# A change to a kernel

A Trainium2 kernel in Tile for eight cores. Each change is traced through the code before it is run; then its result is given, and at the end why.

## The inputs

From the reference program:

~~~python
kernel_name = 'mk_decoder_postln_d1_seqx_r8_51a411'
~~~

The reference program's inputs, by name, type and shape, before any split over the cores:

~~~text
x: bfloat16 [4, 256, 256]
ctx_512: bfloat16 [4, 256, 64]
L0_attn_Wq: bfloat16 [256, 256]
L0_attn_Wk: bfloat16 [256, 64]
L0_attn_Wv: bfloat16 [256, 64]
L0_attn_Wo: bfloat16 [256, 256]
L0_xattn_W0: bfloat16 [8, 64, 32]
L0_xattn_a_self0: bfloat16 [8, 32]
L0_xattn_a_neigh0: bfloat16 [8, 32]
L0_xattn_b0: bfloat16 [8, 32]
L0_xattn_W1: bfloat16 [8, 256, 32]
L0_xattn_a_self1: bfloat16 [8, 32]
L0_xattn_a_neigh1: bfloat16 [8, 32]
L0_xattn_b1: bfloat16 [8, 32]
L0_ffn_gate_w: bfloat16 [256, 8]
L0_ffn_gate_b: bfloat16 [8]
L0_ffn_w1: bfloat16 [8, 256, 1024]
L0_ffn_b1: bfloat16 [8, 1024]
L0_ffn_w2: bfloat16 [8, 1024, 256]
L0_ffn_b2: bfloat16 [8, 256]
~~~

## The kernel

This version passes the check below. Parts that the changes do not touch are left out, as marked.

~~~python
import numpy as np
import concourse.bass as bass
from concourse import mybir
from concourse.kernels.custom_comms.operand import DstId, remote_transfer
from concourse.libnrt import PhysicalAddress, get_dma_mask_from_physical, logical_to_physical_core_id
BF = mybir.dt.bfloat16
F32 = mybir.dt.float32
F32R = mybir.dt.float32r
U32 = mybir.dt.uint32
I32 = mybir.dt.int32
ACT = mybir.ActivationFunctionType
ALU = mybir.AluOpType
AX = mybir.AxisListType
ENG = mybir.EngineType
G8 = [list(range(8))]
ISQ = float(1.0 / np.sqrt(np.float32(8.0)))
# ... lines 17 to 21 left out
def _tables():
# ... lines 23 to 27 left out
    ck, sk = cos.T[pair], sin.T[pair] * sign[:, None]
    rope = np.concatenate([ck, sk], 1)
    row = np.arange(128)
    maskj = (((row % 32) // 8)[:, None] == np.arange(4)[None, :]).astype(np.float32)
    iota = np.broadcast_to(np.arange(8, dtype=np.float32)[None], (128, 8))
    heads = ((row // 8)[:, None] == (row // 8)[None, :]).astype(np.float32)
    misc = np.concatenate([maskj, iota, heads], 1)
    causal, bias = [], []
    for r in range(2):
        causal.append((row[:, None] <= (2 * np.arange(64) + r)[None, :]).astype(np.float32))
        bias.append(np.where(np.arange(256)[None, :] <= (2 * row + r)[:, None], 0.0, -1.0e30).astype(np.float32))
    sel = np.zeros((8, 8, 128), np.float32)
    for h in range(8):
        sel[h, h] = 1.0
    c = np.ascontiguousarray
    return c(rope), c(misc), c(np.stack(causal)), c(np.stack(bias)), sel.reshape(8, 1024)
def _route(arm, rank, sender=None):
    def phys_of(r):
        return logical_to_physical_core_id(arm.logical - arm.logical % 8 + r, arm.node_id_4, trn_type="TRN2")
    phys = phys_of(rank)
    mask = get_dma_mask_from_physical(arm.pa.phys if sender is None else phys_of(sender), phys)
    pa = PhysicalAddress.from_phys(phys)
    return DstId(rid=pa.rid, pnc=pa.pnc), [e for e in range(16) if mask >> e & 1]
def _mask(engines):
    return sum(1 << e for e in engines)
def kernel(tc, ins, outs):
    nc = tc.nc
    out = outs[0]
    rope_np, misc_np, causal_np, bias_np, sel_np = _tables()
    rope_t = nc.inline_tensor(rope_np, name="tab_rope")
    misc_t = nc.inline_tensor(misc_np, name="tab_misc")
    causal_t = nc.inline_tensor(causal_np, name="tab_causal")
    bias_t = nc.inline_tensor(bias_np, name="tab_bias")
    sel_t = nc.inline_tensor(sel_np, name="tab_sel")
# ... lines 62 to 76 stand in the diff
        nc.scalar.dma_start(out=wkk[:], in_=ins["L0_attn_Wk"].rearrange("(k p) n -> p k n", p=128))
        wq = sb.tile([128, 2, 256], BF, name="wq")
        nc.scalar.dma_start(out=wq[:], in_=ins["L0_attn_Wq"].rearrange("(k p) n -> p k n", p=128))
        rope = sb.tile([128, 2, 256], F32, name="rope")
        nc.sync.dma_start(out=rope[:], in_=rope_t[:, :].rearrange("p (s n) -> p s n", s=2))
        misc = sb.tile([128, misc_np.shape[1]], F32, name="misc")
        nc.scalar.dma_start(out=misc[:], in_=misc_t[:, :])
        maskj = misc[:, 0:4]
        iota8 = misc[:, 4:12]
        heads = misc[:, 12:140]
        wv = sb.tile([128, 2, 64], BF, name="wv")
        nc.scalar.dma_start(out=wv[:], in_=ins["L0_attn_Wv"].rearrange("(k p) n -> p k n", p=128))
        pe_par = nc.tensor.snap(nc.tensor.partition_id() % 2)
        dve_par = nc.vector.snap(nc.vector.partition_id() % 2)
        dve_opar = nc.vector.snap(1 - dve_par)
        sp_par = nc.sync.snap(nc.sync.partition_id() % 2)
        sp_opar = nc.sync.snap(1 - sp_par)
        cmask = sb.tile([128, 64], F32, name="cmask")
        nc.sync.dma_start(out=cmask[:], in_=causal_t[bass.ds(sp_par, 1), :, :].rearrange("a p f -> (a p) f"))
        ctx = sb.tile([128, 2, 64], BF, name="ctx")
        ctx_src = ins["ctx_512"][0].rearrange("(i two) d -> i two d", two=2)
        nc.sync.dma_start(out=ctx[:, 0, :], in_=ctx_src[:, bass.ds(sp_par, 1), :])
        nc.sync.dma_start(out=ctx[:, 1, :], in_=ctx_src[:, bass.ds(sp_opar, 1), :])
        w0 = sb.tile([64, 8, 32], BF, name="w0")
        nc.sync.dma_start(out=w0[:], in_=ins["L0_xattn_W0"].rearrange("h f o -> f h o"))
        def bload(key, rows, n):
            t = sb.tile([rows, n], BF, name="bc_" + key)
            ap = ins[key][:]
            if len(ins[key].shape) == 2:
                ap = ap.rearrange("h o -> (h o)")
            nc.sync.dma_start(out=t[:], in_=ap.rearrange("(a n) -> a n", a=1).broadcast_to([rows, n]))
            return t
        as0 = bload("L0_xattn_a_self0", 64, 256)
        an0 = bload("L0_xattn_a_neigh0", 64, 256)
        b0r = bload("L0_xattn_b0", 1, 256)
        xq = sb.tile([128, 256], BF, name="xq")
        nc.sync.dma_start(out=xq[:], in_=ins["x"][0].rearrange("(i two) d -> i two d", two=2)[:, bass.ds(sp_par, 1), :])
        selr = sb.tile([8, 8, 128], F32R, name="selr")
        nc.sync.dma_start(out=selr[:].bitcast(F32), in_=sel_t[:, :].rearrange("k (h n) -> k h n", h=8))
        wo = sb.tile([64, 4, 256], BF, name="wo")
        wo_src = ins["L0_attn_Wo"].rearrange("(g j d) n -> j g d n", g=8, j=4)
        for j in range(4):
            nc.sync.dma_start(out=wo[:, j, :], in_=wo_src[j])
        w1g = sb.tile([128, 2, 8, 32], BF, name="w1g")
        for k in range(2):
            nc.sync.dma_start(out=w1g[:, k], in_=ins["L0_xattn_W1"][:, 128 * k:128 * k + 128, :].rearrange("h f o -> f h o"))
        as1 = bload("L0_xattn_a_self1", 128, 256)
        an1 = bload("L0_xattn_a_neigh1", 128, 256)
        b1r = bload("L0_xattn_b1", 1, 256)
        gb = bload("L0_ffn_gate_b", 128, 8)
        gw = sb.tile([128, 2, 8], BF, name="gw")
        nc.sync.dma_start(out=gw[:], in_=ins["L0_ffn_gate_w"].rearrange("(k p) e -> p k e", p=128))
        fb1 = sb.tile([64, 128], BF, name="fb1")
        nc.sync.dma_start(out=fb1[:], in_=ins["L0_ffn_b1"].rearrange("e (b p) -> (e b) p", p=128))
        fb2 = sb.tile([8, 256], BF, name="fb2")
        nc.sync.dma_start(out=fb2[:], in_=ins["L0_ffn_b2"][:, :])
        cbias = sb.tile([128, 256], F32, name="cbias")
        nc.sync.dma_start(out=cbias[:], in_=bias_t[bass.ds(sp_par, 1), :, :].rearrange("a p f -> (a p) f"))
        fw1 = sb.tile([128, 8, 2, 1024], BF, name="fw1")
        fw2 = sb.tile([128, 8, 8, 256], BF, name="fw2")
# ... lines 137 to 147 stand in the diff
        nc.gpsimd.memset(vdiag[:, :, :, 64:72].bitcast(F32), 1.0)
        eps_t = sb.tile([128, 1], F32, name="eps_t")
        nc.gpsimd.memset(eps_t[:], 1e-5)
        ones_r = sb.tile([1, 128], BF, name="ones_r")
# ... lines 152 to 171 stand in the diff
            for t in range(2):
                nc.tensor.transpose(tp[:, 128 * t:128 * t + 128], x_sb[:, t, 128 * k:128 * k + 128], ident[:])
            if k == 0:
                nc.vector.tensor_copy(xT[:, k, :], tp[:])
            else:
                nc.scalar.copy(xT[:, k, :], tp[:])
        xTo = xT[:].rearrange("p k (i two) -> p k two i", two=2)
        rope_own = rope[:].rearrange("p s (i two) -> p s two i", two=2)
# ... lines 180 to 215 stand in the diff
                rows = slice(32 * gi, 32 * gi + 32)
                if t == 0:
                    nc.tensor.matmul(sc[:], lhsT=kT[rows, b, 0:128], rhs=qbd[rows, b].rearrange("p j q -> p (j q)"), start=True, stop=True, tile_position=(32 * gi, 0))
# ... lines 219 to 251 stand in the diff
        nc.vector.tensor_scalar(okf[:], bdp[:, 0:2], float(np.float32(60.0 / ISQ)), None, op0=ALU.is_le)
        okp = mmt("okp")
# ... lines 254 to 322 stand in the diff
            for g in range(8):
                rows = slice(32 * (g % 4), 32 * (g % 4) + 32)
                for j in range(4):
                    h = 4 * g + j
                    fsc = mmt("fsc")
                    nc.tensor.matmul(fsc[:, 0:256], lhsT=qbd[rows, g // 4, j, :], rhs=kT[rows, g // 4, :], start=True, stop=True, tile_position=(32 * (g % 4), 0))
                    fs = wk.tile([128, 256], F32, name="fs", tag="pt1", bufs=6)
                    nc.vector.tensor_tensor(fs[:], fsc[:, 0:256], cbias[:], op=ALU.add)
                    fm = wk.tile([128, 1], F32, name="fm", bufs=2)
                    nc.vector.tensor_reduce(fm[:], fs[:], axis=AX.X, op=ALU.max)
                    nc.vector.tensor_scalar(fm[:], fm[:], -ISQ, None, op0=ALU.mult)
                    fe = wk.tile([128, 256], F32, name="fe", tag="pt1", bufs=6)
                    nc.scalar.activation(fe[:], fs[:], ACT.Exp, scale=ISQ, bias=fm[:], accum_out=sm[:, h:h + 1])
                    ftp = mmt("ftp")
                    for t in range(2):
                        nc.tensor.transpose(ftp[:, 128 * t:128 * t + 128], fe[:, 128 * t:128 * t + 128], identf[:])
                    fT = wk.tile([128, 2, 128], F32R, name="fT", tag="pt1", bufs=6)
                    nc.vector.tensor_copy(fT[:].rearrange("p t q -> p (t q)"), ftp[:, 0:256])
                    fo = mmt("fo")
                    for t in range(2):
                        nc.tensor.matmul(fo[:, 0:8], lhsT=fT[:, t, :], rhs=vdiag[:, t, g, 0:8], start=(t == 0), stop=(t == 1))
                    nc.vector.tensor_copy(oq[:, g, j, :], fo[:, 0:8])
            nc.vector.reciprocal(sm[:], sm[:])
            oqn = sb.tile([128, 4, 8, 8], F32, name="oqn")
            nc.vector.tensor_tensor(oqn[:].rearrange("p j g d -> p g j d"), oq[:], sm[:].rearrange("p (g j) -> p g j", g=8)[:, :, :, None].broadcast_to([128, 8, 4, 8]), op=ALU.mult)
            for j in range(4):
                fop = mmt("fop")
                nc.tensor.transpose(fop[0:64, 0:128], oqn[:, j].rearrange("p g d -> p (g d)"), identf[:])
                nc.vector.tensor_copy(oT[:, j, :], fop[0:64, 0:128])
# ... lines 352 to 359 stand in the diff
            nc.vector.bn_aggr(mv[:], st[:])
            lv = sb.tile([128, 1], F32, name="lv" + nm)
# ... lines 362 to 403 stand in the diff
                nc.vector.tensor_tensor(z[:], pov[:, :, 0:32], rc[:].broadcast_to([128, 4, 32]), op=ALU.mult)
                mn = sb.tile([128, 128], F32, name=f"mn{l}{half}")
                zf = z[:].rearrange("p h o -> p (h o)")
                nc.vector.tensor_scalar(mn[:], zf, 0.0, None, op0=ALU.min)
                ex = sb.tile([128, 128], F32, name=f"ex{l}{half}")
                nc.scalar.activation(ex[:], mn[:], ACT.Exp)
# ... lines 410 to 440 stand in the diff
                dst, eng = _route(arm, (arm.logical % 8) ^ 1)
                cc.remote_dma_fused([remote_transfer(dst_ids=[dst], dma_engine_mask=_mask(eng[:8]), remote_sem=cc.sems[0].sem, src=t1o[:], dst=t1n[:])])
                cc.remote_dma_fused([remote_transfer(dst_ids=[dst], dma_engine_mask=_mask(eng), remote_sem=cc.sems[1].sem, src=f1o[:], dst=f1n[:])])
# ... lines 444 to 475 stand in the diff
            for q in range(2):
                hp = sct("hp")
                for f in range(4):
                    fb = 4 * q + f
                    for k in range(2):
                        nc.tensor.matmul(hp[:, 128 * f:128 * f + 128], lhsT=fw1[:, e, k, 128 * fb:128 * fb + 128], rhs=x2Tb[:, k, :], start=(k == 0), stop=(k == 1))
                for f in range(4):
                    fb = 4 * q + f
                    nc.scalar.activation(hid[:, fb, :], hp[:, 128 * f:128 * f + 128], ACT.Gelu_apprx_tanh, bias=b1T[:, 8 * e + fb:8 * e + fb + 1])
            hids.append(hid)
        gemm1(0)
        lgp = mmt("lgp")
        for k in range(2):
            nc.tensor.matmul(lgp[:, 0:8], lhsT=x2T[:, k, :], rhs=gwf[:, k, :], start=(k == 0), stop=(k == 1))
        lg = sb.tile([128, 8], F32, name="lg")
        nc.vector.tensor_tensor(lg[:], lgp[:, 0:8], gb[:], op=ALU.add)
        mx8 = sb.tile([128, 8], F32, name="mx8")
        nc.vector.max(mx8[:], lg[:])
        ix8 = sb.tile([128, 8], U32, name="ix8")
        nc.vector.max_index(ix8[:], mx8[:], lg[:])
        ixf = sb.tile([128, 2], F32, name="ixf")
        nc.vector.tensor_copy(ixf[:], ix8[:, 0:2])
        dl = sb.tile([128, 1], F32, name="dl")
        nc.vector.tensor_tensor(dl[:], mx8[:, 0:1], mx8[:, 1:2], op=ALU.subtract)
        th = sb.tile([128, 1], F32, name="th")
        nc.scalar.activation(th[:], dl[:], ACT.Tanh, scale=0.5)
        wt = sb.tile([128, 2], F32, name="wt")
        nc.vector.tensor_scalar(wt[:, 0:1], th[:], 0.5, 0.5, op0=ALU.mult, op1=ALU.add)
        nc.vector.tensor_scalar(wt[:, 1:2], th[:], -0.5, 0.5, op0=ALU.mult, op1=ALU.add)
        oh = sb.tile([128, 2, 8], F32, name="oh")
        for k in range(2):
            nc.vector.tensor_scalar(oh[:, k, :], iota8, ixf[:, k:k + 1], wt[:, k:k + 1], op0=ALU.is_equal, op1=ALU.mult)
        comb = sb.tile([128, 8], F32, name="comb")
        nc.vector.tensor_tensor(comb[:], oh[:, 0, :], oh[:, 1, :], op=ALU.add)
        cbp = mmt("cbp")
        nc.tensor.transpose(cbp[0:8, 0:128], comb[:], identf[:])
        cbT = sb.tile([8, 128], F32R, name="cbT")
        nc.vector.tensor_copy(cbT[:], cbp[0:8, 0:128])
        yb = mmt("yb")
        nc.tensor.matmul(yb[:, 0:256], lhsT=cbT[:], rhs=b2r[:], start=True, stop=True)
        acc = sb.tile([128, 256], F32, name="acc")
        nc.vector.tensor_tensor(acc[:], yb[:, 0:256], x2[:], op=ALU.add)
# ... lines 518 to 528 stand in the diff
        nc.gpsimd.memset(oall[:], 0.0)
        with tc.collective(replica_groups=G8, shared_outs=[oall[:]], sems=1) as cc:
            for arm in tc.SwitchCoreId([ENG.Pool], n=512):
                rank = arm.logical % 8
                dst, eng = _route(arm, 0)
                cc.remote_dma_fused([remote_transfer(dst_ids=[dst], dma_engine_mask=_mask(eng), remote_sem=cc.sems[0].sem, src=ob[:], dst=oall[:, rank, :])])
                if rank == 0:
                    cc.wait_inc(cc.sems[0], sum(len(_route(arm, 0, r)[1]) for r in range(8)), acquire=[oall[:]])
        nc.sync.dma_start(
            out=out.rearrange("b (i two) d -> i b (two d)", two=2),
            in_=oall[:].rearrange("p (b two) d -> p b (two d)", two=2),
        )
~~~

## The check

Each version is built for the chip and then run in the instruction-level simulator with its race detector on. The run must end, and the outputs must be finite and agree with the reference within bounds. A version can fail by a data race, a semaphore race, a deadlock, NaN or inf, wrong values, a read of memory that it has not written, or a refusal by the build. The simulator fills memory that was never written with NaN and refuses most reads of bytes that still belong to an earlier tile. Tile gives a tile its slot at its first write; tiles of one tag take their slots in the order in which the code first writes them, while other ready work may be reordered; a deadlock over slots is found when the kernel is built. The race detector takes semaphore waits and drains, with what follows from them, as order. Queue order serves between TensorE's matmuls and transposes, except in the row-tile case below; on another engine it does not order a compute instruction's write after an earlier compute instruction's read, whatever the distance. It also counts as data races, when nothing orders them, two engines on one PSUM bank and 32-partition quadrant, reads included; two matmuls from different row tiles of one tiling mode into one bank and quadrant; and two Pool instructions in which different Q7 cores both read or both write the same 16 partitions, the cores being counted from each operand's start partition. A wait on an engine's compute instruction covers its earlier compute instructions. Most reads of SBUF or PSUM bytes last written under another tensor's name are refused, padding included.

## Change 1, to the kernel above

~~~diff
--- before.py
+++ after.py
@@ -62,15 +62,27 @@
     with (
         tc.tile_pool(name="sb", bufs=1) as sb,
         tc.tile_pool(name="wk", bufs=3) as wk,
-        tc.tile_pool(name="ps_sc", bufs=5, space=bass.MemoryType.PSUM) as ps_sc,
+        tc.tile_pool(name="ps_sc", bufs=4, space=bass.MemoryType.PSUM) as ps_sc,
         tc.tile_pool(name="ps_mm", bufs=2, space=bass.MemoryType.PSUM) as ps_mm,
-        tc.tile_pool(name="ps_pv", bufs=1, space=bass.MemoryType.PSUM) as ps_pv,
+        tc.tile_pool(name="ps_pv", bufs=2, space=bass.MemoryType.PSUM) as ps_pv,
+        tc.manual_schedule(),
     ):
         def sct(name):
             return ps_sc.tile([128, 512], F32, name=name, tag="sc")
         def mmt(name):
             return ps_mm.tile([128, 512], F32, name=name, tag="mm")
-        nc.scalar.preload_act_table_set("natural_log_exp_and_others")
+        def pvt(name):
+            return ps_pv.tile([128, 512], F32, name=name, tag="pv")
+        wz = sb.tile([128, 512], BF, name="wz")
+        nc.vector.memset(wz[:], 0.0)
+        identf = sb.tile([128, 128], F32, name="identf")
+        nc.gpsimd.memset(identf[:], 0.0)
+        nc.gpsimd.affine_select(out=identf[:], in_=identf[:], compare_op=ALU.not_equal, fill=1.0, base=0, pattern=[[-1, 128]], channel_multiplier=1)
+        ident = sb.tile([128, 128], BF, name="ident")
+        nc.gpsimd.tensor_copy(ident[:], identf[:])
+        warm = pvt("warm")
+        for _ in range(5):
+            nc.tensor.matmul(warm[:], lhsT=wz[:, 0:128], rhs=wz[:], start=True, stop=True)
         x_sb = sb.tile([128, 2, 256], BF, name="x_sb")
         nc.sync.dma_start(out=x_sb[:], in_=ins["x"][0].rearrange("(t p) d -> p t d", p=128))
         wkk = sb.tile([128, 2, 64], BF, name="wkk")
@@ -137,11 +149,7 @@
         for e in range(8):
             nc.sync.dma_start(out=fw1[:, e], in_=ins["L0_ffn_w1"][e].rearrange("(k p) f -> p k f", p=128))
             nc.sync.dma_start(out=fw2[:, e], in_=ins["L0_ffn_w2"][e].rearrange("(b p) d -> p b d", p=128))
-        identf = sb.tile([128, 128], F32, name="identf")
-        nc.gpsimd.memset(identf[:], 0.0)
-        nc.gpsimd.affine_select(out=identf[:], in_=identf[:], compare_op=ALU.not_equal, fill=1.0, base=0, pattern=[[-1, 128]], channel_multiplier=1)
-        ident = sb.tile([128, 128], BF, name="ident")
-        nc.gpsimd.tensor_copy(ident[:], identf[:])
+        nc.scalar.preload_act_table_set("natural_log_exp_and_others")
         vpad = sb.tile([128, 2, 8 * 144], F32R, name="vpad", tag="vpad")
         nc.gpsimd.memset(vpad[:].bitcast(F32), 0.0)
         vdiag = vpad[:].rearrange("p b (g c) -> p b g c", c=144)
@@ -152,20 +160,22 @@
         nc.gpsimd.memset(ones_r[:], 1.0)
         ones_c = sb.tile([128, 1], F32, name="ones_c")
         nc.gpsimd.memset(ones_c[:], 1.0)
-        identr = sb.tile([128, 128], F32R, name="identr")
-        nc.gpsimd.tensor_copy(identr[:], identf[:])
+        identp = sb.tile([128, 128], F32R, name="identp")
+        nc.gpsimd.tensor_scalar(identp[:], identf[:], 0.8, None, op0=ALU.mult)
+        identn = sb.tile([128, 128], F32R, name="identn")
+        nc.gpsimd.tensor_scalar(identn[:], identf[:], -0.8, None, op0=ALU.mult)
         wkr = sb.tile([128, 2, 2, 256], BF, name="wkr")
         wk_src = wkk[:].rearrange("p k (g d) -> p (k g) d", g=8)[:, :, None, :].broadcast_to([128, 16, 4, 8])
         wk_src2 = wkk[:].rearrange("p k (g n two) -> p (k g) n two", g=8, two=2)
         nc.vector.tensor_copy(wkr[:, 0].rearrange("p k (g r d) -> p (k g) r d", g=8, r=4), wk_src)
         wk_dst = wkr[:, 1].rearrange("p k (g r n two) -> p (k g) r n two", g=8, r=4, two=2)
-        for s in range(2):
-            nc.vector.tensor_copy(wk_dst[:, :, :, :, s], wk_src2[:, :, None, :, 1 - s].broadcast_to([128, 16, 4, 4]))
+        for i in range(2):
+            nc.vector.tensor_copy(wk_dst[:, :, :, :, i], wk_src2[:, :, None, :, 1 - i].broadcast_to([128, 16, 4, 4]))
         wqs = sb.tile([128, 2, 256], BF, name="wqs")
         wq_p = wq[:].rearrange("p k (n two) -> p (k n) two", two=2)
         wqs_p = wqs[:].rearrange("p k (n two) -> p (k n) two", two=2)
-        for s in range(2):
-            nc.scalar.copy(wqs_p[:, :, s], wq_p[:, :, 1 - s])
+        for i in range(2):
+            nc.scalar.copy(wqs_p[:, :, i], wq_p[:, :, 1 - i])
         xT = sb.tile([128, 2, 256], BF, name="xT")
         for k in range(2):
             tp = ps_mm.tile([128, 256], BF, name="tp", tag="mm")
@@ -180,36 +190,40 @@
         kT = sb.tile([128, 2, 256], F32R, name="kT")
         qr = sb.tile([128, 2, 128], F32, name="qr")
         qbd = sb.tile([128, 2, 4, 128], F32R, name="qbd", tag="qbd")
-        for b in range(2):
-            kp = mmt("kp")
-            for s in range(2):
+        kps, qps = [], mmt("qp")
+        def proj(b):
+            kp = mmt("kp") if b == 0 else pvt("kp")
+            kps.append(kp)
+            for i in range(2):
                 for k in range(2):
-                    nc.tensor.matmul(kp[:, 256 * s:256 * s + 256], lhsT=wkr[:, s, k, 128 * b:128 * b + 128], rhs=xT[:, k, :], start=(k == 0), stop=(k == 1))
+                    nc.tensor.matmul(kp[:, 256 * i:256 * i + 256], lhsT=wkr[:, i, k, 128 * b:128 * b + 128], rhs=xT[:, k, :], start=(k == 0), stop=(k == 1))
+            for i, w in ((0, wq), (1, wqs)):
+                for k in range(2):
+                    c = 256 * b + 128 * i
+                    nc.tensor.matmul(qps[:, c:c + 128], lhsT=w[:, k, 128 * b:128 * b + 128], rhs=xTo[:, k, bass.ds(pe_par, 1), :], start=(k == 0), stop=(k == 1))
+        def rotate(b):
             kt = wk.tile([128, 2, 256], F32, name="kt", bufs=2)
-            nc.vector.tensor_tensor(kt[:].rearrange("p s n -> p (s n)"), kp[:], rope[:].rearrange("p s n -> p (s n)"), op=ALU.mult)
-            qp = mmt("qp")
-            for s, w in ((0, wq), (1, wqs)):
-                for k in range(2):
-                    nc.tensor.matmul(qp[:, 128 * s:128 * s + 128], lhsT=w[:, k, 128 * b:128 * b + 128], rhs=xTo[:, k, bass.ds(pe_par, 1), :], start=(k == 0), stop=(k == 1))
+            nc.vector.tensor_tensor(kt[:].rearrange("p s n -> p (s n)"), kps[b][:], rope[:].rearrange("p s n -> p (s n)"), op=ALU.mult)
+            nc.gpsimd.tensor_tensor(kT[:, b, :], kt[:, 0, :], kt[:, 1, :], op=ALU.add)
             qt = wk.tile([128, 2, 128], F32, name="qt", bufs=2)
-            nc.vector.tensor_tensor(qt[:].rearrange("p s (a n) -> p s a n", a=1), qp[:, 0:256].rearrange("p (s a n) -> p s a n", s=2, a=1), rope_own[:, :, bass.ds(dve_par, 1), :], op=ALU.mult)
-            nc.gpsimd.tensor_tensor(kT[:, b, :], kt[:, 0, :], kt[:, 1, :], op=ALU.add)
+            nc.vector.tensor_tensor(qt[:].rearrange("p s (a n) -> p s a n", a=1), qps[:, 256 * b:256 * b + 256].rearrange("p (s a n) -> p s a n", s=2, a=1), rope_own[:, :, bass.ds(dve_par, 1), :], op=ALU.mult)
             nc.vector.tensor_tensor(qr[:, b], qt[:, 0, :], qt[:, 1, :], op=ALU.add)
             for j in range(4):
-                if j < 2:
+                if j < 2 or (b == 1 and j < 3):
                     nc.vector.tensor_scalar(qbd[:, b, j, :], qr[:, b], maskj[:, j:j + 1], None, op0=ALU.mult)
+                elif b == 0:
+                    nc.scalar.activation(qbd[:, b, j, :], qr[:, b], ACT.Copy, scale=maskj[:, j:j + 1])
                 else:
-                    nc.scalar.activation(qbd[:, b, j, :], qr[:, b], ACT.Copy, scale=maskj[:, j:j + 1])
-            if b == 0:
-                for t in range(2):
-                    vp = mmt("vp")
-                    for k in range(2):
-                        nc.tensor.matmul(vp[:, 0:64], lhsT=xT[:, k, 128 * t:128 * t + 128], rhs=wv[:, k, :], start=(k == 0), stop=(k == 1))
-                    nc.vector.tensor_copy(vdiag[:, t, :, 0:8], vp[:, 0:64].rearrange("p (g d) -> p g d", g=8))
-        pv = ps_pv.tile([128, 4, 128], F32, name="pv", tag="pv")
-        pvf = pv[:].rearrange("p j q -> p (j q)")
+                    nc.gpsimd.tensor_scalar(qbd[:, b, j, :], qr[:, b], maskj[:, j:j + 1], None, op0=ALU.mult)
+        proj(0)
+        proj(1)
+        vp = pvt("vp")
+        for t in range(2):
+            for k in range(2):
+                nc.tensor.matmul(vp[:, 64 * t:64 * t + 64], lhsT=xT[:, k, 128 * t:128 * t + 128], rhs=wv[:, k, :], start=(k == 0), stop=(k == 1))
+        rotate(0)
         cm4 = cmask[:, None, :].broadcast_to([128, 4, 64])
-        def qk_exp(b, t):
+        def qk(b, t):
             res = []
             for gi in range(4):
                 sc = sct("sc")
@@ -219,33 +233,73 @@
                 else:
                     nc.tensor.matmul(sc[:, 0:256].rearrange("p (j q) -> p j q", j=4), lhsT=kT[rows, b, 128:256], rhs=qbd[rows, b, :, 64:128], start=True, stop=True, tile_position=(32 * gi, 0))
                 res.append(sc)
+            return res
+        def expo(t, scs):
             w = 128 if t == 0 else 64
+            pts = []
             for gi in range(4):
                 pt = wk.tile([128, 4, w], F32R, name=f"pt{t}", tag=f"pt{t}", bufs=6)
-                nc.scalar.activation(pt[:], res[gi][:, 0:4 * w].rearrange("p (j q) -> p j q", j=4), ACT.Exp, scale=ISQ)
-                eng = nc.vector if t == 0 else nc.gpsimd
-                eng.tensor_tensor(pt[:, :, 0:64], pt[:, :, 0:64].bitcast(F32), cm4, op=ALU.mult)
-                res[gi] = pt
-            return res
-        def pv_acc(b, t, pts, first, last):
+                nc.scalar.activation(pt[:], scs[gi][:, 0:4 * w].rearrange("p (j q) -> p j q", j=4), ACT.Exp, scale=ISQ)
+                pts.append(pt)
+            return pts
+        def mask(t, pts):
+            for gi in range(4):
+                eng = nc.gpsimd if (t == 1 and gi % 2) else nc.vector
+                eng.tensor_tensor(pts[gi][:, :, 0:64], pts[gi][:, :, 0:64].bitcast(F32), cm4, op=ALU.mult)
+        def pv_acc(b, t, pts):
             for gi, pt in enumerate(pts):
                 g = 4 * b + gi
-                dst = pvf if t == 0 else pv[:, :, 64:128]
-                src = pt[:].rearrange("p j q -> p (j q)") if t == 0 else pt[:]
-                nc.tensor.matmul(dst, lhsT=vpad[:, t, 136 * g:136 * g + 128], rhs=src, start=(first and gi == 0), stop=(last and gi == 3), skip_group_check=True)
-        waves = [(0, 0), (0, 1), (1, 0), (1, 1)]
-        prev = None
-        for i, (b, t) in enumerate(waves):
-            cur = qk_exp(b, t)
-            if prev is not None:
-                pv_acc(*prev, first=(i == 1), last=False)
-            prev = (b, t, cur)
-        pv_acc(*prev, first=False, last=True)
+                lhs = vpad[:, t, 136 * g:136 * g + 128]
+                if t == 0:
+                    nc.tensor.matmul(pvs[0][:, 0:256].rearrange("p (j q) -> p j q", j=4), lhsT=lhs, rhs=pt[:, :, 0:64], start=(g == 0), stop=(g == 7))
+                    nc.tensor.matmul(pvs[1][:, 0:256].rearrange("p (j q) -> p j q", j=4), lhsT=lhs, rhs=pt[:, :, 64:128], start=(g == 0), stop=False)
+                else:
+                    nc.tensor.matmul(pvs[1][:, 0:256].rearrange("p (j q) -> p j q", j=4), lhsT=lhs, rhs=pt[:], start=False, stop=(g == 7))
+        oT = sb.tile([64, 4, 128], F32R, name="oT")
+        def normalise(half):
+            src = pvs[half]
+            lns = wk.tile([64, 256], F32, name="lns", tag="pt1", bufs=6)
+            nc.scalar.activation(lns[:], src[64:128, 0:256], ACT.Ln)
+            rs = wk.tile([64, 256], F32, name="rs", tag="pt1", bufs=6)
+            nc.scalar.activation(rs[:], lns[:], ACT.Exp, scale=-1.0)
+            nc.vector.tensor_tensor(oT[:, :, 64 * half:64 * half + 64], src[0:64, 0:256].rearrange("p (j q) -> p j q", j=4), rs[:].rearrange("p (j q) -> p j q", j=4), op=ALU.mult)
+        s00 = qk(0, 0)
+        p00 = expo(0, s00)
+        rotate(1)
+        for t in range(2):
+            nc.vector.tensor_copy(vdiag[:, t, :, 0:8], vp[:, 64 * t:64 * t + 64].rearrange("p (g d) -> p g d", g=8))
+        pvs = [pvt("pva"), pvt("pvb")]
+        s10 = qk(1, 0)
+        mask(0, p00)
+        p10 = expo(0, s10)
+        pv_acc(0, 0, p00)
+        tmp0 = sb.tile([64, 2, 8, 32], F32, name="tmp0")
+        for i, a in enumerate((as0, an0)):
+            nc.gpsimd.tensor_tensor(tmp0[:, i], w0[:], a[:].rearrange("p (h o) -> p h o", h=8), op=ALU.mult)
+        kmx = sb.tile([128, 2], F32, name="kmx")
         qmx = sb.tile([128, 2], F32, name="qmx")
-        kmx = sb.tile([128, 2], F32, name="kmx")
+        ctp = ps_mm.tile([64, 2, 128], BF, name="ctp", tag="mm")
+        for r in range(2):
+            nc.tensor.transpose(ctp[:, r, :], ctx[:, r, :], ident[:])
+        mask(0, p10)
+        s01 = qk(0, 1)
+        p01 = expo(1, s01)
+        pv_acc(1, 0, p10)
+        mask(1, p01)
+        cT = sb.tile([64, 2, 128], BF, name="cT")
+        nc.vector.tensor_copy(cT[:], ctp[:])
+        cTr = sb.tile([64, 2, 128], F32R, name="cTr")
+        nc.vector.tensor_copy(cTr[:], ctp[:])
+        wsn0 = sb.tile([64, 16], F32R, name="wsn0")
+        with nc.allow_low_precision("fp32r operand"):
+            nc.vector.tensor_reduce(wsn0[:], tmp0[:].rearrange("p s h o -> p (s h) o"), axis=AX.X, op=ALU.add)
         nc.vector.tensor_reduce(qmx[:], qr[:], axis=AX.X, op=ALU.max, apply_absolute_value=True)
         nc.vector.tensor_reduce(kmx[:], kT[:].bitcast(F32), axis=AX.X, op=ALU.max, apply_absolute_value=True)
         nc.vector.tensor_tensor(qmx[:], qmx[:], kmx[:], op=ALU.mult)
+        s11 = qk(1, 1)
+        normalise(0)
+        p11 = expo(1, s11)
+        pv_acc(0, 1, p01)
         bdp = mmt("bdp")
         nc.tensor.matmul(bdp[:, 0:2], lhsT=heads, rhs=qmx[:], start=True, stop=True)
         okf = sb.tile([128, 2], F32, name="okf")
@@ -254,69 +308,48 @@
         nc.tensor.matmul(okp[0:1, 0:2], lhsT=ones_c[:], rhs=okf[:], start=True, stop=True)
         oki = sb.tile([1, 1], I32, name="oki")
         nc.vector.tensor_reduce(oki[:], okp[0:1, 0:2], axis=AX.X, op=ALU.min)
-        cT = sb.tile([64, 2, 128], BF, name="cT")
-        ctp = ps_mm.tile([64, 2, 128], BF, name="ctp", tag="mm")
-        for r in range(2):
-            nc.tensor.transpose(ctp[:, r, :], ctx[:, r, :], ident[:])
-        nc.vector.tensor_copy(cT[:], ctp[:])
-        cTr = sb.tile([64, 2, 128], F32R, name="cTr")
-        nc.gpsimd.tensor_copy(cTr[:], cT[:])
-        wsn0 = sb.tile([64, 16], F32R, name="wsn0")
-        tmp0 = sb.tile([64, 2, 8, 32], F32, name="tmp0")
-        for i, a in enumerate((as0, an0)):
-            nc.gpsimd.tensor_tensor(tmp0[:, i], w0[:], a[:].rearrange("p (h o) -> p h o", h=8), op=ALU.mult)
-        with nc.allow_low_precision("fp32r operand"):
-            nc.vector.tensor_reduce(wsn0[:], tmp0[:].rearrange("p s h o -> p (s h) o"), axis=AX.X, op=ALU.add)
+        mask(1, p11)
         wor = sb.tile([64, 4, 256], F32R, name="wor")
         nc.gpsimd.tensor_copy(wor[:], wo[:])
+        okv = nc.values_load(oki[0:1, 0:1], engines=[ENG.PE, ENG.Activation, ENG.DVE], min_val=0, max_val=128)
+        pv_acc(1, 1, p11)
+        stp = mmt("stp")
+        nc.tensor.matmul(stp[:, 0:8], lhsT=cTr[:, 0, :], rhs=wsn0[:, 0:8], start=True, stop=True)
+        ttp = mmt("ttp")
+        for r in range(2):
+            nc.tensor.matmul(ttp[0:8, 128 * r:128 * r + 128], lhsT=wsn0[:, 8:16], rhs=cTr[:, r, :], start=True, stop=True)
+        s0 = sb.tile([128, 2, 8], F32, name="s0")
+        t0 = sb.tile([8, 2, 128], F32R, name="t0")
+        nc.vector.tensor_copy(t0[:].rearrange("k r n -> k (r n)"), ttp[0:8, 0:256])
+        nc.vector.tensor_copy(s0[:, 0], stp[:, 0:8])
+        nc.vector.tensor_scalar(s0[:, 1], stp[:, 0:8], -1.0, None, op0=ALU.mult)
         w1r = sb.tile([128, 2, 272], F32R, name="w1r")
         nc.gpsimd.tensor_copy(w1r[:, :, 0:256], w1g[:].rearrange("p k h o -> p k (h o)"))
         tmp1 = sb.tile([128, 2, 2, 256], F32, name="tmp1", tag="P")
         for i, a in enumerate((as1, an1)):
             for k in range(2):
                 nc.gpsimd.tensor_tensor(tmp1[:, k, i, :], w1g[:, k].rearrange("p h o -> p (h o)"), a[:], op=ALU.mult)
-        with nc.allow_low_precision("fp32r operand"):
-            for k in range(2):
-                nc.vector.tensor_reduce(w1r[:, k, 256:272], tmp1[:, k].rearrange("p s (h o) -> p (s h) o", h=8), axis=AX.X, op=ALU.add)
-        def hl_split(dst, psum):
-            v = psum.rearrange("p (h o) -> p h o", h=8)
-            nc.scalar.copy(dst[:, :, 0:32], v)
-            nc.vector.tensor_tensor(dst[:, :, 33:65], v, dst[:, :, 0:32], op=ALU.subtract)
-        feat0 = sb.tile([128, 2, 8, 66], BF, name="feat0")
-        nc.gpsimd.memset(feat0[:, :, :, 32:33], 1.0)
-        for r in range(2):
-            fp = mmt("fp")
-            nc.tensor.matmul(fp[:, 0:256], lhsT=cT[:, r, :], rhs=w0[:].rearrange("p h o -> p (h o)"), start=True, stop=False)
-            nc.tensor.matmul(fp[:, 0:256], lhsT=ones_r[:], rhs=b0r[:], start=False, stop=True)
-            hl_split(feat0[:, r], fp[:, 0:256])
-        stp = mmt("stp")
-        nc.tensor.matmul(stp[:, 0:8], lhsT=cTr[:, 0, :], rhs=wsn0[:, 0:8], start=True, stop=True)
-        s0 = sb.tile([128, 8], F32, name="s0")
-        nc.vector.tensor_scalar(s0[:], stp[:, 0:8], -0.8, None, op0=ALU.mult)
-        ttp = mmt("ttp")
-        nc.tensor.matmul(ttp[0:8, 0:256], lhsT=wsn0[:, 8:16], rhs=cTr[:].rearrange("p r n -> p (r n)"), start=True, stop=True)
-        t0 = sb.tile([8, 2, 128], F32R, name="t0")
-        nc.vector.tensor_copy(t0[:].rearrange("k r n -> k (r n)"), ttp[0:8, 0:256])
-        def lrelu_scores(l, sneg, tT):
-            A = sb.tile([128, 8, 256], F32R, name=f"A{l}", tag="A")
+        def spread(tT):
             banks = []
             for hp in range(4):
                 tb = sct("tb")
                 for hh in range(2):
-                    nc.tensor.matmul(tb[:, 256 * hh:256 * hh + 256], lhsT=selr[:, 2 * hp + hh, :], rhs=tT[:].rearrange("k r n -> k (r n)"), start=(hh == 0), stop=False, skip_group_check=True)
-                for hh in range(2):
-                    h = 2 * hp + hh
-                    nc.scalar.activation(A[:, h, :], tb[:, 256 * hh:256 * hh + 256], ACT.Relu, bias=sneg[:, h:h + 1], scale=-0.8)
-                    nc.tensor.matmul(tb[:, 256 * hh:256 * hh + 256], lhsT=identr[:], rhs=A[:, h, :], start=False, stop=True, skip_group_check=True)
+                    for r in range(2):
+                        nc.tensor.matmul(tb[:, 256 * hh + 128 * r:256 * hh + 128 * r + 128], lhsT=selr[:, 2 * hp + hh, :], rhs=tT[r], start=(hh == 0 and r == 0), stop=False, skip_group_check=True)
                 banks.append(tb)
             return banks
-        lns = wk.tile([64, 512], F32, name="lns", tag="pt0", bufs=6)
-        nc.scalar.activation(lns[:], pvf[64:128, :], ACT.Ln)
-        rs = wk.tile([64, 512], F32, name="rs", tag="pt0", bufs=6)
-        nc.scalar.activation(rs[:], lns[:], ACT.Exp, scale=-1.0)
-        oT = sb.tile([64, 4, 128], F32R, name="oT")
-        nc.vector.tensor_tensor(oT[:].rearrange("p j q -> p (j q)"), pvf[0:64, :], rs[:], op=ALU.mult)
-        okv = nc.values_load(oki[0:1, 0:1], engines=[ENG.PE, ENG.Activation, ENG.DVE], min_val=0, max_val=128)
+        def bend(l, h, banks, sv, A, act):
+            src = banks[h // 2][:, 256 * (h % 2):256 * (h % 2) + 256]
+            if act:
+                nc.scalar.activation(A[:, h, :], src, ACT.Relu, bias=sv[:, 1, h:h + 1], scale=-1.0)
+            else:
+                nc.vector.tensor_scalar(A[:, h, :], src, sv[:, 0, h:h + 1], 0.0, op0=ALU.add, op1=ALU.min)
+        def addback(h, banks, A, act):
+            dst = banks[h // 2][:, 256 * (h % 2):256 * (h % 2) + 256]
+            nc.tensor.matmul(dst, lhsT=(identp if act else identn)[:], rhs=A[:, h, :], start=False, stop=True, skip_group_check=True)
+        banks0 = spread([t0[:, 0, :], t0[:, 1, :]])
+        normalise(1)
+        A0 = sb.tile([128, 8, 256], F32R, name="A0", tag="A")
         with tc.If(okv < 128):
             oq = sb.tile([128, 8, 4, 8], F32, name="oq")
             sm = sb.tile([128, 32], F32, name="sm")
@@ -352,8 +385,7 @@
         yp = mmt("yp")
         for j in range(4):
             nc.tensor.matmul(yp[:, 0:256], lhsT=oT[:, j, :], rhs=wor[:, j, :], start=(j == 0), stop=(j == 3))
-        banks0 = lrelu_scores(0, s0, t0)
-        def layernorm(dst, src, nm):
+        def ln_stats(src, nm):
             st = sb.tile([128, 6], F32, name="st" + nm)
             nc.vector.bn_stats(st[:], src)
             mv = sb.tile([128, 2], F32, name="mv" + nm)
@@ -362,42 +394,70 @@
             nc.scalar.activation(lv[:], mv[:, 1:2], ACT.Ln, bias=eps_t[:])
             rstd = sb.tile([128, 1], F32, name="rstd" + nm)
             nc.scalar.activation(rstd[:], lv[:], ACT.Exp, scale=-0.5)
+            return mv, rstd
+        def layernorm(dst, src, nm):
+            mv, rstd = ln_stats(src, nm)
             nc.vector.tensor_scalar(dst, src, mv[:, 0:1], rstd[:], op0=ALU.subtract, op1=ALU.mult)
+        for h in range(6):
+            bend(0, h, banks0, s0, A0, True)
+            addback(h, banks0, A0, True)
         x1p = sb.tile([128, 256], F32, name="x1p")
         nc.vector.tensor_tensor(x1p[:], yp[:, 0:256], xq[:], op=ALU.add)
         x1 = sb.tile([128, 256], F32, name="x1")
-        layernorm(x1[:], x1p[:], "1")
+        mv1, rstd1 = ln_stats(x1p[:], "1")
+        for h in range(6, 8):
+            bend(0, h, banks0, s0, A0, False)
+            addback(h, banks0, A0, False)
+        nc.vector.tensor_scalar(x1[:], x1p[:], mv1[:, 0:1], rstd1[:], op0=ALU.subtract, op1=ALU.mult)
         mk = sb.tile([128, 2, 128], F32, name="mk")
         x1v = x1[:].rearrange("p (i two) -> p two i", two=2)
         for i, par in enumerate((dve_par, dve_opar)):
             nc.vector.tensor_scalar(mk[:, i:i + 1, :], x1v[:, bass.ds(par, 1), :], 1.0, 1e10, op0=ALU.subtract, op1=ALU.mult)
         mkf = mk[:].rearrange("p r i -> p (r i)")
-        def gat(l, banks, feats, finish):
+        feat0 = sb.tile([128, 2, 8, 66], BF, name="feat0")
+        nc.gpsimd.memset(feat0[:, :, :, 32:33], 1.0)
+        for r in range(2):
+            fp = mmt("fp")
+            nc.tensor.matmul(fp[:, 0:256], lhsT=cT[:, r, :], rhs=w0[:].rearrange("p h o -> p (h o)"), start=True, stop=False)
+            nc.tensor.matmul(fp[:, 0:256], lhsT=ones_r[:], rhs=b0r[:], start=False, stop=True)
+            fs0 = wk.tile([128, 8, 32], F32, name="fs0", tag="pt1", bufs=6)
+            nc.scalar.copy(fs0[:], fp[:, 0:256].rearrange("p (h o) -> p h o", h=8))
+            nc.gpsimd.tensor_copy(feat0[:, r, :, 0:32], fs0[:])
+            nc.gpsimd.tensor_tensor(feat0[:, r, :, 33:65], fs0[:], feat0[:, r, :, 0:32], op=ALU.subtract)
+        def gat(l, banks, feats, sv, A, finish):
             nm = sb.tile([128, 8], F32, name=f"nm{l}")
             P = sb.tile([128, 8, 256], BF, name=f"P{l}", tag="P")
             e = sb.tile([128, 9, 256], F32, name=f"e{l}", tag="vpad")
-            for h in range(8):
+            pos = {}
+            def a_op(h, act):
+                bend(l, h, banks, sv, A, act)
+                addback(h, banks, A, act)
+            def t_op(h):
                 nc.vector.tensor_tensor_reduce(out=e[:, h, :], in0=banks[h // 2][:, 256 * (h % 2):256 * (h % 2) + 256], in1=mkf, scale=-1.0, scalar=3.0e38, op0=ALU.add, op1=ALU.min, accum_out=nm[:, h:h + 1])
+            def e_op(h):
                 nc.scalar.activation(P[:, h, :], e[:, h, :], ACT.Exp, bias=nm[:, h:h + 1], scale=-1.0)
-            for half in range(2):
-                po = mmt("po")
-                pov = po[:, 0:132].rearrange("p (h c) -> p h c", h=4)
-                for hp in range(2):
-                    ptp = ps_sc.tile([128, 2, 2, 128], BF, name="ptp", tag="sc")
-                    for hh in range(2):
-                        for r in range(2):
-                            nc.tensor.transpose(ptp[:, hh, r, :], P[:, 4 * half + 2 * hp + hh, 128 * r:128 * r + 128], ident[:])
-                    PT = wk.tile([128, 2, 2, 128], BF, name="PT", tag="PT")
-                    if l == 0 and hp == 0:
-                        nc.scalar.copy(PT[:], ptp[:])
-                    else:
-                        nc.vector.tensor_copy(PT[:], ptp[:])
-                    for hh in range(2):
-                        h4 = 2 * hp + hh
-                        h = 4 * half + h4
-                        for r in range(2):
-                            nc.tensor.matmul(pov[:, h4, :], lhsT=PT[:, hh, r, :], rhs=feats[r][:, h, 0:33], start=(r == 0), stop=False, skip_group_check=True)
-                            nc.tensor.matmul(pov[:, h4, 0:32], lhsT=PT[:, hh, r, :], rhs=feats[r][:, h, 33:65], start=False, stop=(r == 1), skip_group_check=True)
+            def p_op(hp, act):
+                ptp = ps_pv.tile([128, 2, 2, 128], BF, name="ptp", tag="pv")
+                for hh in range(2):
+                    for r in range(2):
+                        nc.tensor.transpose(ptp[:, hh, r, :], P[:, 2 * hp + hh, 128 * r:128 * r + 128], ident[:])
+                PT = wk.tile([128, 2, 2, 128], BF, name="PT", tag="PT")
+                if act:
+                    nc.scalar.copy(PT[:], ptp[:])
+                else:
+                    nc.vector.tensor_copy(PT[:], ptp[:])
+                half = hp // 2
+                if hp % 2 == 0:
+                    pos[half] = mmt("po")
+                pov = pos[half][:, 0:132].rearrange("p (h c) -> p h c", h=4)
+                for hh in range(2):
+                    h4 = 2 * (hp % 2) + hh
+                    h = 2 * hp + hh
+                    for r in range(2):
+                        nc.tensor.matmul(pov[:, h4, :], lhsT=PT[:, hh, r, :], rhs=feats[r][:, h, 0:33], start=(h4 == 0 and r == 0), stop=False, skip_group_check=True)
+                        nc.tensor.matmul(pov[:, h4, 0:32], lhsT=PT[:, hh, r, :], rhs=feats[r][:, h, 33:65], start=False, stop=(r == 1), skip_group_check=True)
+            def finish_half(half):
+                pov = pos[half][:, 0:132].rearrange("p (h c) -> p h c", h=4)
                 rc = sb.tile([128, 4, 1], F32, name=f"rc{l}{half}")
                 nc.vector.reciprocal(rc[:], pov[:, :, 32:33])
                 z = sb.tile([128, 4, 32], F32, name=f"z{l}{half}")
@@ -410,31 +470,79 @@
                 hh_ = sb.tile([128, 128], F32, name=f"h{l}{half}")
                 nc.vector.scalar_tensor_tensor(hh_[:], ex[:], -1.0, zf, op0=ALU.add, op1=ALU.max)
                 finish(half, hh_)
+            if l == 0:
+                for h in range(8):
+                    t_op(h)
+                for h in range(4):
+                    e_op(h)
+                p_op(0, True)
+                e_op(4)
+                e_op(5)
+                p_op(1, True)
+                e_op(6)
+                e_op(7)
+                p_op(2, True)
+                p_op(3, False)
+            else:
+                a_op(1, True)
+                a_op(0, False)
+                a_op(2, False)
+                a_op(3, True)
+                t_op(0)
+                t_op(1)
+                a_op(4, False)
+                e_op(0)
+                a_op(5, True)
+                t_op(2)
+                e_op(1)
+                a_op(6, True)
+                t_op(3)
+                e_op(2)
+                a_op(7, True)
+                t_op(4)
+                e_op(3)
+                t_op(5)
+                p_op(0, True)
+                e_op(4)
+                t_op(6)
+                e_op(5)
+                t_op(7)
+                p_op(1, True)
+                e_op(6)
+                e_op(7)
+                p_op(2, True)
+                p_op(3, False)
+            finish_half(0)
+            finish_half(1)
         hT = sb.tile([128, 2, 128], F32R, name="hT")
         def fin0(half, h):
             hTp = mmt("hTp")
             nc.tensor.transpose(hTp[:, 0:128], h[:], identf[:])
             nc.vector.tensor_copy(hT[:, half, :], hTp[:, 0:128])
-        gat(0, banks0, [feat0[:, 0], feat0[:, 1]], fin0)
+        gat(0, banks0, [feat0[:, 0], feat0[:, 1]], s0, A0, fin0)
+        with nc.allow_low_precision("fp32r operand"):
+            for k in range(2):
+                nc.vector.tensor_reduce(w1r[:, k, 256:272], tmp1[:, k].rearrange("p s (h o) -> p (s h) o", h=8), axis=AX.X, op=ALU.add)
         t1p = mmt("t1p")
         for k in range(2):
             nc.tensor.matmul(t1p[0:8, 0:128], lhsT=w1r[:, k, 264:272], rhs=hT[:, k, :], start=(k == 0), stop=(k == 1))
-        t1o = sb.tile([8, 128], F32, name="t1o")
+        t1o = sb.tile([8, 128], F32R, name="t1o")
         nc.vector.tensor_copy(t1o[:], t1p[0:8, 0:128])
         f1p = mmt("f1p")
         nc.tensor.matmul(f1p[:, 0:256], lhsT=ones_r[:], rhs=b1r[:], start=True, stop=False, skip_group_check=True)
-        nc.tensor.matmul(f1p[:, 256:272], lhsT=hT[:, 0, :], rhs=w1r[:, 0, 256:272], start=False, stop=False, skip_group_check=True)
-        nc.tensor.matmul(f1p[:, 256:272], lhsT=hT[:, 1, :], rhs=w1r[:, 1, 256:272], start=False, stop=True, skip_group_check=True)
         for k in range(2):
-            nc.tensor.matmul(f1p[:, 0:256], lhsT=hT[:, k, :], rhs=w1r[:, k, 0:256], start=False, stop=(k == 1), skip_group_check=True)
-        s1 = sb.tile([128, 8], F32, name="s1")
-        nc.vector.tensor_scalar(s1[:], f1p[:, 256:264], -0.8, None, op0=ALU.mult)
+            nc.tensor.matmul(f1p[:, 0:272], lhsT=hT[:, k, :], rhs=w1r[:, k, :], start=False, stop=(k == 1), skip_group_check=True)
+        s1 = sb.tile([128, 2, 8], F32, name="s1")
         f1o = sb.tile([128, 8, 66], BF, name="f1o")
         nc.gpsimd.memset(f1o[:, :, 32:33], 1.0)
         nc.gpsimd.memset(f1o[:, :, 65:66], 0.0)
-        hl_split(f1o, f1p[:, 0:256])
+        f1v = f1p[:, 0:256].rearrange("p (h o) -> p h o", h=8)
+        nc.scalar.copy(f1o[:, :, 0:32], f1v)
+        nc.vector.tensor_copy(s1[:, 0], f1p[:, 256:264])
+        nc.vector.tensor_scalar(s1[:, 1], f1p[:, 256:264], -1.0, None, op0=ALU.mult)
+        nc.vector.tensor_tensor(f1o[:, :, 33:65], f1v, f1o[:, :, 0:32], op=ALU.subtract)
         f1n = sb.tile([128, 8, 66], BF, name="f1n")
-        t1n = sb.tile([8, 128], F32, name="t1n")
+        t1n = sb.tile([8, 128], F32R, name="t1n")
         with tc.collective(replica_groups=G8, shared_outs=[t1n[:], f1n[:]], sems=3) as cc:
             passed = cc.remote_sem_update_broadcast(cc.sems[2]).ins
             for arm in tc.SwitchCoreId([ENG.Pool], n=512):
@@ -444,32 +552,30 @@
             cc.wait_inc(cc.sems[0], 8, acquire=[t1n[:]])
             cc.wait_inc(cc.sems[1], 16, acquire=[f1n[:]])
             cc.wait_inc(cc.sems[2], passed.remote_sem_inc(), block_collective=True)
-        t1 = sb.tile([8, 2, 128], F32R, name="t1")
-        nc.vector.tensor_copy(t1[:, 0, :], t1o[:])
-        nc.vector.tensor_copy(t1[:, 1, :], t1n[:])
-        banks1 = lrelu_scores(1, s1, t1)
+        banks1 = spread([t1o[:], t1n[:]])
+        A1 = sb.tile([128, 8, 256], F32R, name="A1", tag="A")
         x2p = sb.tile([128, 256], F32, name="x2p")
         def fin1(half, h):
             nc.vector.tensor_tensor(x2p[:, 128 * half:128 * half + 128], x1[:, 128 * half:128 * half + 128], h[:], op=ALU.add)
-        gat(1, banks1, [f1o[:], f1n[:]], fin1)
+        gat(1, banks1, [f1o[:], f1n[:]], s1, A1, fin1)
         x2 = sb.tile([128, 256], F32, name="x2")
         layernorm(x2[:], x2p[:], "2")
         nc.scalar.preload_act_table_set("gelu_apprx_tanh_and_others")
+        gwf = sb.tile([128, 2, 8], F32, name="gwf")
+        nc.gpsimd.tensor_copy(gwf[:], gw[:])
+        b2r = sb.tile([8, 256], F32R, name="b2r")
+        nc.gpsimd.tensor_copy(b2r[:], fb2[:])
+        b1p = ps_mm.tile([128, 64], BF, name="b1p", tag="mm")
+        nc.tensor.transpose(b1p[:], fb1[:], ident[0:64, 0:64])
+        b1T = sb.tile([128, 64], F32, name="b1T")
         x2Tp = mmt("x2Tp")
         for k in range(2):
             nc.tensor.transpose(x2Tp[:, 128 * k:128 * k + 128], x2[:, 128 * k:128 * k + 128], identf[:])
         x2Tb = sb.tile([128, 2, 128], BF, name="x2Tb")
         nc.vector.tensor_copy(x2Tb[:].rearrange("p k n -> p (k n)"), x2Tp[:, 0:256])
+        nc.vector.tensor_copy(b1T[:], b1p[:])
         x2T = sb.tile([128, 2, 128], F32, name="x2T")
         nc.vector.tensor_copy(x2T[:].rearrange("p k n -> p (k n)"), x2Tp[:, 0:256])
-        b1p = ps_mm.tile([128, 64], BF, name="b1p", tag="mm")
-        nc.tensor.transpose(b1p[:], fb1[:], ident[0:64, 0:64])
-        b1T = sb.tile([128, 64], F32, name="b1T")
-        nc.vector.tensor_copy(b1T[:], b1p[:])
-        gwf = sb.tile([128, 2, 8], F32, name="gwf")
-        nc.gpsimd.tensor_copy(gwf[:], gw[:])
-        b2r = sb.tile([8, 256], F32R, name="b2r")
-        nc.gpsimd.tensor_copy(b2r[:], fb2[:])
         hids = []
         def gemm1(e):
             hid = wk.tile([128, 8, 128], BF, name="hid", tag="pt0", bufs=6)
@@ -518,11 +624,12 @@
         for e in range(8):
             if e < 7:
                 gemm1(e + 1)
+            else:
+                nc.scalar.preload_act_table_set("natural_log_exp_and_others")
             ye = mmt("ye")
             for fb in range(8):
                 nc.tensor.matmul(ye[:, 0:256], lhsT=hids[e][:, fb, :], rhs=fw2[:, e, fb, :], start=(fb == 0), stop=(fb == 7))
             nc.vector.scalar_tensor_tensor(acc[:], ye[:, 0:256], comb[:, e:e + 1], acc[:], op0=ALU.mult, op1=ALU.add)
-        nc.scalar.preload_act_table_set("natural_log_exp_and_others")
         ob = sb.tile([128, 256], BF, name="ob")
         layernorm(ob[:], acc[:], "3")
         oall = sb.tile([128, 8, 256], BF, name="oall", tag="qbd")
~~~

### Trace

1. The hunks in order.
   - Pools: `ps_sc` goes from 5 to 4, `ps_pv` from 1 to 2, and `tc.manual_schedule()` is entered. `pvt`, `wz` and `warm` are new, and the identities move up.
   - `identr` becomes `identp` (0.8) and `identn` (-0.8). The table preload moves.
   - Projections: `kps`, one shared `qps`, and `kp`/`vp` in tag "pv". `rotate` is split off and Pool takes some `qbd` writes.
   - Attention: `qk`, `expo`, `mask`, `pv_acc` into `pvs[0]`/`pvs[1]`, and `normalise` per half. Tags "pt0" and "pt1" have 6 buffers.
   - GAT preparation: `spread`, `bend`, `addback`. `s0` is now [128,2,8]. `tmp1` keeps tag "P". The reduction of `tmp1` into `w1r` leaves this place.
   - `gat`: `ptp` goes to tag "pv" and the operations are split into `a_op`, `t_op`, `e_op`, `p_op`, `finish_half`.
   - After `gat(0, ...)`: the `w1r` reductions arrive. `f1p` uses 272 columns at once, and `t1o`/`t1n` become F32R.
   - Tail: gate and bias preparation reordered, preload moved into the last expert trip.

2. PSUM space. Each tile is one 2 KiB bank at most: 4 + 2 + 2 = 8 banks, the number the Trainium skill gives per partition. It fits exactly.

3. Tag "pv", two slots. The order of first writes is `warm`, `kp`(1), `vp`, `pva`, `pvb`, then the `ptp` tiles. `vp` follows the last use of `warm`. `pva` and `pvb` are first written in `pv_acc(0, 0, p00)`, after `rotate(1)` has read `kps[1]` and the `vdiag` copies have read `vp`. `ptp` comes after `normalise(1)`. Each earlier tile's last reader stands earlier in the code, so this closes.

4. Tag "mm", two slots. `tp`, `tp`, `kp`(0), `qp`, `ctp`, `bdp`, `okp`, `stp`, `ttp`. `ctp` needs `kp`(0), read in `rotate(0)`; `bdp` needs `qp`, read in `rotate(1)`. Later, `pos[0]` and `pos[1]` hold both slots until `finish_half(0)`. There `z` reads `pov` before `finish` asks for `hTp`, so a slot is free. It closes.

5. Tag "sc", four slots. `s00` fills four; `s10` follows `expo(0, s00)`; `s01` follows `p10`; `s11` follows `p01`; `tb` follows `p11`. All four `tb` banks stay until the `t_op` reads, and `ptp` no longer uses this tag. It closes.

6. Tag "pt0", six slots. `p00` takes four and `p10[0]`, `p10[1]` take the last two. `p10[2]` needs `p00[0]`, whose last reader is in `pv_acc(0, 0, p00)`, written after `p10 = expo(0, s10)`. Is that a cycle? The waiting instruction is on ScalarE. The releasing matmul is on TensorE, behind `s10` and `mask(0, p00)`, neither of which waits for `p10`. With queues kept per engine there is no cycle. If the manual order were one list over all engines, it would already stick here; the printed lines do not settle that.

7. Tag "pt1". `p01` takes four, `lns` and `rs` two. `p11[0]` and `p11[1]` can follow `lns` and `rs`; `p11[2]` needs `p01[0]`, freed in `pv_acc(0, 1, p01)` one line later on TensorE, which needs only `mask(1, p01)`. The form is that of step 6: no cycle between engine queues.

8. Arithmetic of the leaky ReLU. The ScalarE path gives relu(-t - s) = -min(t + s, 0), and `identp` adds 0.8 times that. The VectorE path gives min(t + s, 0), and `identn` adds -0.8 times it. Both leave t - 0.8·min(t + s, 0). The missing s is constant along a row and drops out of the softmax. `s0[:, 1]` and `s1[:, 1]` hold -s. The values agree.

9. Accumulation bits. `spread` starts only at `hh == 0 and r == 0`; the other three quarters find their bits clear and overwrite. `po` starts only at `h4 == 0 and r == 0`, with the same effect. In `f1p`, the bias matmul starts over 0:256; the first `[0:272]` matmul adds there and overwrites 256:272. `pvs[1]` starts at g = 0 and gets the t = 1 terms without a start. By the zero-region rule of the Trainium skill's PSUM page, all four are right.

10. Tags of the bufs=1 pool "sb". "vpad": `e0` comes after the last `vpad` matmul. "A": `A1` follows the last `addback` of layer 0. Tag "P" has `tmp1` as `tag="P"` (2·2·256·4 = 4096 bytes) and `P = sb.tile([128, 8, 256], BF, name=f"P{l}", tag="P")` (8·256·2 = 4096 bytes), one slot. Who reads `tmp1` last? The moved line `nc.vector.tensor_reduce(w1r[:, k, 256:272], tmp1[:, k]...`, which now stands after `gat(0, banks0, ...)`. Before the change it stood well before `gat`.

11. Following that by queue. In `gat(0)`, `e_op(0)` is the first write of `P0` on ScalarE. It must wait for the slot, so for both `tmp1` reductions on VectorE. On VectorE in code order: the eight `t_op(h)`, then the copy of `p_op(3, False)`, then the `finish_half` operations, then the reductions. The copy of `p_op(3)` reads `ptp`, which TensorE transposes from `P[:, 6]` and `P[:, 7]`, written by `e_op(6)` and `e_op(7)` behind `e_op(0)`. So `e_op(0)` waits for the reductions, the reductions stand behind `p_op(3)`'s copy, and that copy waits for `e_op(7)`. This is a cycle.

12. Can reordering break it? The reductions depend only on Pool's `tmp1`, so a free scheduler could hoist them before the copy. But the diff enters `tc.manual_schedule()`, and the hand interleaving of `a_op`, `t_op`, `e_op` makes sense only if code order is kept. With code order kept per engine, step 11 stands on every schedule. How far that mode follows code order is not printed, so some doubt remains.

13. Remaining places. `t1o` and `t1n` are F32R on both ends of the transfer, same bytes. `wz` is memset before `warm`. `w1r[:, k, 256:272]` is written before `t1p` reads it. Pool's new operands (`qbd`, `kT`, `fs0`, `feat0` among them) are all SBUF. These close.

14. Weighing. The slot of tag "P" is the one cycle in the changed code: `P0` cannot be written until `tmp1` is read, and that read is queued behind consumers of `P0`. The build finds such a slot deadlock, before any value is computed. The waits of steps 6 and 7 point the same way if the order is stricter still. The forecast is a deadlock at build, with a pass possible only if the reductions are hoisted.

Verdict before the run: it deadlocks (chance of passing: 14 in 100).

### Result

The version deadlocked.

~~~text
concourse.bass_interp.DeadlockException: Deadlock detected!
Tile P0_1124 (needed by I-1134, InstActivation from kernel.py::438) is waiting for a slot of tag 'P' of pool 'sb' (bufs=1); all of that tag's slots are held by tmp1_445.
If the tiles on a line above must be live at the same time, raise bufs= for their tag or give some of them another tag.
Core 0, ins I-1135, InstActivation from kernel.py::438 deadlocked waiting for instruction I-1134, InstActivation from kernel.py::438 to start in instruction I-1135
Core 0, ins I-1136, InstActivation from kernel.py::438 deadlocked waiting for instruction I-1135, InstActivation from kernel.py::438 to start in instruction I-1136
Core 0, ins I-1139, InstMatmult from kernel.py::443 deadlocked waiting for instruction I-1134, InstActivation from kernel.py::438 to complete in instruction I-1139
Core 0, ins I-1140, InstMatmult from kernel.py::443 deadlocked waiting for instruction I-1134, InstActivation from kernel.py::438 to complete in instruction I-1140
Core 0, ins I-1140, InstMatmult from kernel.py::443 deadlocked waiting for instruction I-1139, InstMatmult from kernel.py::443 to start in instruction I-1140
Core 0, ins I-1141, InstMatmult from kernel.py::443 deadlocked waiting for instruction I-1140, InstMatmult from kernel.py::443 to start in instruction I-1141
Core 0, ins I-1142, InstMatmult from kernel.py::443 deadlocked waiting for instruction I-113
~~~

## Trying a fix

Steps 10 and 11 found this fault. The message has `P0_1124`, needed by I-1134, waiting for tag 'P' (bufs=1), held by `tmp1_445`. A repair has to free `P0` from the late `w1r` reductions; a slot of its own for `tmp1` keeps their new place.

~~~diff
--- before.py
+++ after.py
@@ -326,5 +326,5 @@
         w1r = sb.tile([128, 2, 272], F32R, name="w1r")
         nc.gpsimd.tensor_copy(w1r[:, :, 0:256], w1g[:].rearrange("p k h o -> p k (h o)"))
-        tmp1 = sb.tile([128, 2, 2, 256], F32, name="tmp1", tag="P")
+        tmp1 = sb.tile([128, 2, 2, 256], F32, name="tmp1")
         for i, a in enumerate((as1, an1)):
             for k in range(2):
~~~

`e_op(0)` no longer waits for the reductions, and `P1` waits only for the transposes of `P0`, all of them earlier on TensorE. The cost is 4096 bytes per partition. The printed SBUF tiles come to roughly 186 KiB with it, below the usable 208 KiB or so. The PSUM tags and the other shared SBUF tags close when followed in code order. A second fault hidden behind the deadlock, such as a race or a wrong value, remains the main risk. Chance of passing: 85 in 100.

The patched version passed the check.

The run confirms that the slot of tag "P" was the fault and that the space holds; the patched version was not run on a chip. The patch cures the fault and adds no order. It keeps the late reductions and gives up 4096 bytes per partition. The 186 KiB in the forecast is an estimate from the printed tiles, which the run did not print. Moving the two reductions back before `gat` is another place to mend, not tried.

## Why change 1 failed

The rule, from the message and the code: a bufs=1 tag is released only after its holder's last use, and in hand-ordered code that use must not stand on its engine's queue behind anything that waits for the next tile. Before the change the reductions stood right after the `tmp1` products and before `gat`, which protected the shared slot.

On a chip. The build stops while the instructions are being ordered, so no program exists and nothing reaches a chip.

The trace in hindsight. The forecast of the trace was right. Steps 10 and 11 decided it, and step 2's count of 4 + 2 + 2 = 8 banks holds.

Step 13 lists `kT` among Pool's new operands, but the Pool add into `kT` stood in the kernel before the change too; nothing turns on it. Step 12's doubt was whether the reductions could be hoisted under `tc.manual_schedule()`; the deadlock shows that they were not. Steps 6 and 7 left open a stricter order over all engines. The patched version keeps those "pt0" and "pt1" lines unchanged and passes, so no cycle lies there, and step 14's remark that they "point the same way" under a stricter order falls away.

To carry over. When a change moves the last use of a tile later in hand-ordered code, check the later tile of its tag that needs its slot: nothing that stands ahead of that use on its engine may wait, through data or through another engine's queue, for that later tile's first write. With bufs=1 the later tile is simply the next one of the tag.
